# Three folded pairs per slot in the attention row-maximum ring, with in-place folding and reordered slot work

A Trainium2 kernel in raw Bass, reviewed for correctness before it was run.

## The reference

~~~python
import numpy as np
import jax
import jax.numpy as jnp
def _softmax(x, axis=-1):
    return jax.nn.softmax(x, axis=axis)
def _gelu(x):
    return jax.nn.gelu(x, approximate=True)
def _silu(x):
    return jax.nn.silu(x)
def _sigmoid(x):
    return jax.nn.sigmoid(x)
def _layernorm(x, axis=-1, eps=1e-05):
    m = jnp.mean(x, axis=axis, keepdims=True)
    v = jnp.var(x, axis=axis, keepdims=True)
    return (x - m) / jnp.sqrt(v + eps)
def _scatter_add(tgt, idx, src, axis=0):
    return tgt.at[idx].add(src)
def _segment_sum(src, seg, n):
    return jax.ops.segment_sum(src, seg, n)
kernel_name = 'mk_adaln_d1_jaxref_r4_2e6611'
def setup_inputs(seed: int=0):
    np.random.seed(seed)
    _w = jnp.asarray
    def _L0_attn_setup():
        import jax, jax.numpy as jnp
        import numpy as np
        DIM = 256
        NUM_HEADS = 16
        HD = DIM // NUM_HEADS
        ROPE_DIM = 64
        ROPE_BASE = 10000.0
        def _apply_rope(t):
            D = t.shape[-1]
            N = t.shape[2]
            pos = jnp.arange(N, dtype=t.dtype)
            inv = 1.0 / ROPE_BASE ** (jnp.arange(0, D, 2, dtype=t.dtype) / D)
            freqs = pos[:, None] * inv[None, :]
            cos = jnp.cos(freqs)[None, None]
            sin = jnp.sin(freqs)[None, None]
            e = t[..., 0::2]
            o = t[..., 1::2]
            eo = e * cos - o * sin
            oo = e * sin + o * cos
            return jnp.stack([eo, oo], axis=-1).reshape(t.shape)
        key = jax.random.key(seed)
        ks = jax.random.split(key, 5)
        B, N = (2, 512)
        s = 0.02
        return {'x': jax.random.normal(ks[0], (B, N, DIM), dtype=jnp.float32), 'qkv_w': jax.random.normal(ks[1], (3 * DIM, DIM), dtype=jnp.float32) * s, 'qkv_b': jax.random.normal(ks[2], (3 * DIM,), dtype=jnp.float32) * s, 'proj_w': jax.random.normal(ks[3], (DIM, DIM), dtype=jnp.float32) * s, 'proj_b': jax.random.normal(ks[4], (DIM,), dtype=jnp.float32) * s}
    _L0_attn_in = _L0_attn_setup()
    def _L0_ffn_setup():
        import jax, jax.numpy as jnp
        import numpy as np
        H = 256
        M = 128
        E = 16
        TOP_K = 4
        N_GROUP = 4
        TOPK_GROUP = 2
        SCALE = 2.5
        B, S = (2, 256)
        def _gate(x2d, gate_kernel, gate_bias):
            n = x2d.shape[0]
            logits = jnp.dot(x2d.astype(jnp.float32), gate_kernel.astype(jnp.float32))
            scores = jax.nn.sigmoid(logits)
            scores_for_choice = scores + gate_bias
            group_scores = scores_for_choice.reshape(n, N_GROUP, E // N_GROUP)
            top2 = jax.lax.top_k(group_scores, k=2)[0]
            group_sum = jnp.sum(top2, axis=-1)
            group_idx = jax.lax.top_k(group_sum, k=TOPK_GROUP)[1]
            group_mask = jnp.zeros_like(group_sum).at[jnp.arange(n)[:, None], group_idx].set(1.0)
            score_mask = jnp.repeat(group_mask[:, :, None], E // N_GROUP, axis=2).reshape(n, E)
            masked_scores = jnp.where(score_mask > 0, scores_for_choice, 0.0)
            topk_weight, topk_idx = jax.lax.top_k(masked_scores, k=TOP_K)
            topk_weight = topk_weight / (jnp.sum(topk_weight, axis=-1, keepdims=True) + 1e-20)
            topk_weight = topk_weight * SCALE
            return (topk_idx, topk_weight)
        key = jax.random.key(seed)
        ks = jax.random.split(key, 9)
        sc_h = 1.0 / np.sqrt(H)
        sc_m = 1.0 / np.sqrt(M)
        return {'hidden_states': jax.random.normal(ks[0], (B, S, H), jnp.float32), 'gate_kernel': jax.random.normal(ks[1], (H, E), jnp.float32) * sc_h, 'gate_bias': jax.random.normal(ks[2], (E,), jnp.float32) * 0.01, 'w_gate': jax.random.normal(ks[3], (E, H, M), jnp.float32) * sc_h, 'w_up': jax.random.normal(ks[4], (E, H, M), jnp.float32) * sc_h, 'w_down': jax.random.normal(ks[5], (E, M, H), jnp.float32) * sc_m, 'sw_gate': jax.random.normal(ks[6], (H, 2 * M), jnp.float32) * sc_h, 'sw_up': jax.random.normal(ks[7], (H, 2 * M), jnp.float32) * sc_h, 'sw_down': jax.random.normal(ks[8], (2 * M, H), jnp.float32) * (1.0 / np.sqrt(2 * M))}
    _L0_ffn_in = _L0_ffn_setup()
    _L0_c = _w((lambda *s: np.random.randn(*s).astype(np.float32) * 0.05)(16, 256))
    _L0_wmod = _w((lambda *s: np.random.randn(*s).astype(np.float32) * 0.05)(256, 6 * 256) * 256 ** (-0.5))
    _d = {'L0_attn_x': _L0_attn_in['x'], 'L0_attn_qkv_w': _L0_attn_in['qkv_w'], 'L0_attn_qkv_b': _L0_attn_in['qkv_b'], 'L0_attn_proj_w': _L0_attn_in['proj_w'], 'L0_attn_proj_b': _L0_attn_in['proj_b'], 'L0_ffn_gate_kernel': _L0_ffn_in['gate_kernel'], 'L0_ffn_gate_bias': _L0_ffn_in['gate_bias'], 'L0_ffn_w_gate': _L0_ffn_in['w_gate'], 'L0_ffn_w_up': _L0_ffn_in['w_up'], 'L0_ffn_w_down': _L0_ffn_in['w_down'], 'L0_ffn_sw_gate': _L0_ffn_in['sw_gate'], 'L0_ffn_sw_up': _L0_ffn_in['sw_up'], 'L0_ffn_sw_down': _L0_ffn_in['sw_down'], 'L0_c': _L0_c, 'L0_wmod': _L0_wmod}
    _x0 = _d['L0_attn_x']
    _d['L0_attn_x'] = jax.random.normal(jax.random.fold_in(jax.random.key(seed), 1), (16, 512, 256), dtype=_x0.dtype)
    del _x0
    return _d
def reference(L0_attn_x, L0_attn_qkv_w, L0_attn_qkv_b, L0_attn_proj_w, L0_attn_proj_b, L0_ffn_gate_kernel, L0_ffn_gate_bias, L0_ffn_w_gate, L0_ffn_w_up, L0_ffn_w_down, L0_ffn_sw_gate, L0_ffn_sw_up, L0_ffn_sw_down, L0_c, L0_wmod):
    def _L0_attn_ref(x, qkv_w, qkv_b, proj_w, proj_b):
        import jax, jax.numpy as jnp
        import numpy as np
        DIM = 256
        NUM_HEADS = 16
        HD = DIM // NUM_HEADS
        ROPE_DIM = 64
        ROPE_BASE = 10000.0
        def _apply_rope(t):
            D = t.shape[-1]
            N = t.shape[2]
            pos = jnp.arange(N, dtype=t.dtype)
            inv = 1.0 / ROPE_BASE ** (jnp.arange(0, D, 2, dtype=t.dtype) / D)
            freqs = pos[:, None] * inv[None, :]
            cos = jnp.cos(freqs)[None, None]
            sin = jnp.sin(freqs)[None, None]
            e = t[..., 0::2]
            o = t[..., 1::2]
            eo = e * cos - o * sin
            oo = e * sin + o * cos
            return jnp.stack([eo, oo], axis=-1).reshape(t.shape)
        B, N, C = x.shape
        H, D = (NUM_HEADS, HD)
        scale = D ** (-0.5)
        qkv = x @ qkv_w.T + qkv_b
        qkv = qkv.reshape(B, N, 3, H, D).transpose(2, 0, 3, 1, 4)
        q, k, v = (qkv[0], qkv[1], qkv[2])
        q = jnp.concatenate([_apply_rope(q[..., :ROPE_DIM]), q[..., ROPE_DIM:]], axis=-1)
        k = jnp.concatenate([_apply_rope(k[..., :ROPE_DIM]), k[..., ROPE_DIM:]], axis=-1)
        attn = jnp.einsum('bhnd,bhmd->bhnm', q, k) * scale
        attn = jax.nn.softmax(attn, axis=-1)
        out = jnp.einsum('bhnm,bhmd->bhnd', attn, v)
        out = out.transpose(0, 2, 1, 3).reshape(B, N, C)
        return out @ proj_w.T + proj_b
    def _L0_ffn_ref(hidden_states, gate_kernel, gate_bias, w_gate, w_up, w_down, sw_gate, sw_up, sw_down):
        import jax, jax.numpy as jnp
        import numpy as np
        H = 256
        M = 128
        E = 16
        TOP_K = 4
        N_GROUP = 4
        TOPK_GROUP = 2
        SCALE = 2.5
        B, S = (2, 256)
        def _gate(x2d, gate_kernel, gate_bias):
            n = x2d.shape[0]
            logits = jnp.dot(x2d.astype(jnp.float32), gate_kernel.astype(jnp.float32))
            scores = jax.nn.sigmoid(logits)
            scores_for_choice = scores + gate_bias
            group_scores = scores_for_choice.reshape(n, N_GROUP, E // N_GROUP)
            top2 = jax.lax.top_k(group_scores, k=2)[0]
            group_sum = jnp.sum(top2, axis=-1)
            group_idx = jax.lax.top_k(group_sum, k=TOPK_GROUP)[1]
            group_mask = jnp.zeros_like(group_sum).at[jnp.arange(n)[:, None], group_idx].set(1.0)
            score_mask = jnp.repeat(group_mask[:, :, None], E // N_GROUP, axis=2).reshape(n, E)
            masked_scores = jnp.where(score_mask > 0, scores_for_choice, 0.0)
            topk_weight, topk_idx = jax.lax.top_k(masked_scores, k=TOP_K)
            topk_weight = topk_weight / (jnp.sum(topk_weight, axis=-1, keepdims=True) + 1e-20)
            topk_weight = topk_weight * SCALE
            return (topk_idx, topk_weight)
        orig_shape = hidden_states.shape
        x = hidden_states.reshape(-1, orig_shape[-1])
        topk_idx, topk_weight = _gate(x, gate_kernel, gate_bias)
        onehot = (topk_idx[:, :, None] == jnp.arange(E)[None, None, :]).astype(topk_weight.dtype)
        combine = jnp.einsum('nke,nk->ne', onehot, topk_weight)
        g = jnp.einsum('nh,ehm->enm', x, w_gate)
        u = jnp.einsum('nh,ehm->enm', x, w_up)
        inter = jax.nn.silu(g) * u
        y_e = jnp.einsum('enm,emh->enh', inter, w_down)
        y = jnp.einsum('ne,enh->nh', combine, y_e)
        shared = jnp.dot(jax.nn.silu(jnp.dot(x, sw_gate)) * jnp.dot(x, sw_up), sw_down)
        return (y + shared).reshape(orig_shape)
    x = L0_attn_x
    mod = (_silu(L0_c) @ L0_wmod).reshape(L0_c.shape[0], 6, 1, -1)
    sa, ca, ga, sb, cb, gb = (mod[:, 0], mod[:, 1], mod[:, 2], mod[:, 3], mod[:, 4], mod[:, 5])
    ga = (2 * (ga >= 0) - 1) * jnp.maximum(jnp.abs(ga), 0.25)
    gb = (2 * (gb >= 0) - 1) * jnp.maximum(jnp.abs(gb), 0.25)
    h = _layernorm(x, axis=-1) * (1 + ca) + sa
    x = x + ga * _L0_attn_ref(h, L0_attn_qkv_w, L0_attn_qkv_b, L0_attn_proj_w, L0_attn_proj_b)
    h = _layernorm(x, axis=-1) * (1 + cb) + sb
    x = x + gb * _L0_ffn_ref(h, L0_ffn_gate_kernel, L0_ffn_gate_bias, L0_ffn_w_gate, L0_ffn_w_up, L0_ffn_w_down, L0_ffn_sw_gate, L0_ffn_sw_up, L0_ffn_sw_down)
    return x
_drawn_inputs = setup_inputs
def setup_inputs(seed=0):
    import zlib
    import numpy as np
    out = dict(_drawn_inputs(seed))
    spreads = {}
    factors = {'L0_attn_qkv_w': 8.0,
     'L0_attn_qkv_b': 7.368,
     'L0_attn_proj_w': 6.954,
     'L0_attn_proj_b': 12.203}
    for name, (base, spread) in spreads.items():
        noise = np.random.default_rng([zlib.crc32(name.encode()), seed]).standard_normal(out[name].shape)
        drawn = base * np.exp(spread * noise) if base else spread * noise
        out[name] = jnp.asarray(drawn.astype(out[name].dtype))
    for name, factor in factors.items():
        out[name] = (out[name] * factor).astype(out[name].dtype)
    return out
~~~

## The kernel before

This version passed the check below.

Parts that the change does not touch are left out, as marked.

~~~python
from contextlib import ExitStack
import numpy as np
import concourse.bass as bass
from concourse import mybir
F32 = mybir.dt.float32
F32R = mybir.dt.float32r
BF16 = mybir.dt.bfloat16
ALU = mybir.AluOpType
ACT = mybir.ActivationFunctionType
AX = mybir.AxisListType
P = 128
NB, N, C = 16, 512, 256
H, HD = 16, 16
HALF = HD // 2
E, M = 16, 128
SLOTS = E + 2
TT = N // P
CT = C // P
Q4 = H // 4
LN_EPS = 1e-5
TOPK_EPS = 1e-20
ROUTE_SCALE = 2.5
GATE_MIN = 0.25
SM_SCALE = float(HD) ** -0.5
CONST_DMAS = 11
SENTINEL = -3.0e38
Q_PART = (0, 0, 1, 1, 0, 2)
K_PART = (0, 1, 0, 1, 2, 0)
GROUPS = len(Q_PART)
ROWS = GROUPS * HD
SHIFT_ROWS = 2
SA, CA, GA, GPB, SB, CB, GB = range(0, 14, 2)
MODS = 14
PAIRS = H * TT // 2
RING = PAIRS + 2
TILES = H * TT
GRP = TILES // 4
LN_STEPS = 3 * TT + 1
ROPE_STEPS = 12
PART_STEPS = 8
NORM_STEPS = 4
RT_STEPS = 32
STACK_DMAS = 2 * 2 * GROUPS
SHARED = SLOTS - E
MAX_SLOTS = range(1, 8)
EXP_GROUPS = {8: 4, 9: 3, 10: 3, 11: 3, 12: 3}
FOLDED = 2
FOLD_SLOTS = MAX_SLOTS[:-1]
ROWS_SLOT = MAX_SLOTS[-1] + 1
FOLD_STEPS = 5
LOAD_X = 3
LN1_STATS, LN1_ROWS, LN1_TURN, LN1_SPLIT = 9, 10, 11, 12
TAIL = 13
VW = HD + 1
def build(nc, x, cT, wmod, wqkv, qkb, vb, pw, pb, gk, gb, wffn, cosT, sinT, ident_in, tri_in, out):
    ctx = ExitStack()
    with ctx:
        def sb(name, shape, dt=F32):
            return ctx.enter_context(nc.sbuf_tensor(name, shape, dt))
        def sem(name):
            return ctx.enter_context(nc.semaphore(name))
        wgu_hi = sb("wgu_hi", [P, SLOTS, 2, CT, M], F32R)
        wgu_lo = sb("wgu_lo", [P, SLOTS, 2, CT, M], BF16)
        wd_hi = sb("wd_hi", [P, SLOTS, C], F32R)
        wd_lo = sb("wd_lo", [P, SLOTS, C], BF16)
        wqkv_hi = sb("wqkv_hi", [P, CT, 3 * C], F32R)
        wqkv_lo = sb("wqkv_lo", [P, CT, 3 * C], BF16)
        pw_s = sb("pw_s", [P, Q4, C])
# ... lines 69 to 97 left out
        in_lo = sb("in_lo", [P, N], F32R)
        mx = sb("mx", [P, TILES])
        m12 = sb("m12", [P, 2, 2, 32], BF16)
        mT = sb("mT", [32, 2, 2, P], BF16)
        st1, st2 = sb("st1", [P, TT, 6]), sb("st2", [P, TT, 6])
        mv1, mv2 = sb("mv1", [P, TT, 2]), sb("mv2", [P, TT, 2])
        ve1, ve2 = sb("ve1", [P, TT]), sb("ve2", [P, TT])
        rstd1, rstd2 = sb("rstd1", [P, TT]), sb("rstd2", [P, TT])
        rv = sb("rv", [P, TT, E])
        cd = nc.dram_tensor("combine_rows", [E, N], F32, kind="Internal").ap()
        S4 = ctx.enter_context(nc.psum_tensor("S4", [P, 4, N], F32))
        S = [S4[:, i, :] for i in range(4)]
        G = ctx.enter_context(nc.psum_tensor("G", [P, N], F32))
        U = ctx.enter_context(nc.psum_tensor("U", [P, N], F32))
        Y = [ctx.enter_context(nc.psum_tensor(f"Y{i}", [P, N], F32)) for i in range(2)]
        O = S[3]
        wmod_v = qs[:, :, :].rearrange("p h n -> p (h n)").bitcast(F32)[:, 0:CT * 6 * C] \
            .rearrange("p (c n) -> p c n", c=CT)
        ptf = pt[:, :, :, :].rearrange("p a b n -> p (a b) n")
        wqkv_v = pt[:, :, :, :].rearrange("p a b n -> p (a b n)")[:, 0:CT * 3 * C] \
            .rearrange("p (c n) -> p c n", c=CT)
        parts = [ptf[:, 3 * t:3 * t + 3, :].rearrange("p a n -> p (a n)").bitcast(BF16)
                 .rearrange("p (j r n) -> p j r n", j=3, r=2) for t in range(2)]
        tiles_b = [ptf[:, 2 * i:2 * i + 2, :].rearrange("p a n -> p (a n)").bitcast(BF16)
                   .rearrange("p (j n) -> p j n", n=N) for i in range(2)]
        folds = [ptf[:, 4 + i, :].bitcast(BF16)[:, 0:2 * FOLDED * (N >> i + 1)]
                 .rearrange("p (j n) -> p j n", j=2 * FOLDED) for i in range(4)]
        rope_a, rope_b = (ptf[:, 6, :], ptf[:, 7, :]), nrm[:, :]
        v_heads = [v_s[:, t, 0:H * VW].rearrange("p (h d) -> p h d", h=H) for t in range(TT)]
        scratch = on[:, :, :].rearrange("p q n -> p (q n)")
        at = [0]
        def cut(*shape):
            n = int(np.prod(shape))
            v = scratch[:, at[0]:at[0] + n]
            at[0] += n
            names = "abc"[:len(shape)]
            return v.rearrange(f"p ({' '.join(names)}) -> p {' '.join(names)}",
                               **dict(zip(names[1:], shape[1:]))) if len(shape) > 1 else v
        rp, rq = cut(4 * TT, 2), cut(4 * TT, 2)
        rs_ = cut(5, 4 * TT)
        rk = cut(2, 16 * TT)
        rw, rr = cut(TT, E + 4), cut(TT, E + 4)
        r8 = cut(TT, 8)
        rsel = cut(TT, E)
        rsum = cut(3, TT)
        comb = cut(TT, E)
        c_raw = hf[:, 0, 0:CT * NB]
        c_tanh, c_silu = nrm[:, 0:CT * NB], nrm[:, CT * NB:2 * CT * NB]
# ... lines 146 to 148 left out
        def upper(ap):
            return ap.bitcast(BF16)[:, 1::2]
        s_const = sem("s_const")
        s_wmod, s_wq, s_x0 = sem("s_wmod"), sem("s_wq"), sem("s_x0")
# ... lines 153 to 176 left out
        s_rd = sem("s_rd")
        s_fo = sem("s_fo")
        s_mm = sem("s_mm")
        s_mrow = [sem("s_mrow0"), sem("s_mrow1")]
# ... lines 181 to 194 left out
        s_cb = [sem(f"s_cb{i}") for i in range(3)]
        cb_uses = [len(range(i, E, 3)) for i in range(3)]
        s_g, s_u = sem("s_g"), sem("s_u")
        s_th = sem("s_th")
        s_ih = sem("s_ih")
        s_fd = sem("s_fd")
        s_fp = sem("s_fp")
        s_dn = sem("s_dn")
        s_ye = sem("s_ye")
        s_yt = sem("s_yt")
        s_ya = sem("s_ya")
        s_out = sem("s_out")
        s_x2 = sem("s_x2")
        def later(b):
            return not isinstance(b, int) or b > 0
        x_t = x.rearrange("b (t p) c -> b p t c", p=P)
        out_t = out.rearrange("b (t p) c -> b p t c", p=P)
        ring_of, folded = {}, {}
        start = 0
        for e in MAX_SLOTS:
            rows = 0 if e == MAX_SLOTS[4] else None
            if e in FOLD_SLOTS:
                direct = list(range(start, start + (3 if rows is None else 2)))
                start = direct[-1] + 1
                folded[e] = [("pair", start), ("pair", start + 1)]
                start += FOLDED
                items = [("pair", k) for k in direct]
                if rows is not None:
                    items.insert(1, ("rows", rows))
                ring_of[e] = [items[0], folded[e][0], items[1], folded[e][1], items[2]]
            else:
                ring_of[e] = [("pair", k) for k in range(start, PAIRS)]
        ring_of[ROWS_SLOT] = [("rows", 1)]
        ring = [item for items in ring_of.values() for item in items]
        ring_at = {item: i for i, item in enumerate(ring)}
        assert len(ring) == RING and len(ring_at) == RING
        by_act = [any(item in pairs for pairs in folded.values()) for item in ring]
        nth = [by_act[:i + 1].count(by_act[i]) for i in range(RING)]
        ring_act, ring_dve = by_act.count(True), by_act.count(False)
        steps_of_folds = FOLD_STEPS * len(FOLD_SLOTS)
        def maxima_of(e):
            own = [item for item in ring_of[e] if item not in folded.get(e, [])]
            return own[0:2] + [("fold", e - 1)] * (e - 1 in folded) + own[2:]
        half_done = {}
        for e in MAX_SLOTS:
            for item in maxima_of(e):
                pairs = [k for _, k in folded[item[1]]] if item[0] == "fold" else [item[1]] * (item[0] == "pair")
                for k in pairs:
                    half_done[k // (PAIRS // 2)] = item
        groups_of = {}
        start = 0
        for e, groups in EXP_GROUPS.items():
            groups_of[e] = list(range(start, start + groups))
            start += groups
        assert start == GRP
        rows_slot = [next(e for e in ring_of if ("rows", k) in ring_of[e]) for k in range(2)]
        block = ctx.enter_context(nc.Block())
        @block.sync
        def _(sp):
            def load_cb(f, x):
                if x < 3:
                    last = max(k for k in range(E) if k % 3 == x)
                    if later(f):
                        sp.wait_ge(s_fp, 2 * SLOTS * (f - 1) + 2 * (SHARED + last) + 1)
                else:
                    sp.wait_ge(s_fp, 2 * SLOTS * f + 2 * (SHARED + x - 3) + 1)
                sp.dma_start(cb[:, x % 3, :], cd[x, :].partition_broadcast(P)).then_inc(s_cb[x % 3], 16)
            def shift_rows(b, half):
                sp.wait_ge(s_rd, ring_dve * b + nth[ring_at[("rows", half)]])
                for part in range(SHIFT_ROWS):
                    dst = qs[ROWS + part:ROWS + part + 1, half * 8:half * 8 + 8, :] \
                        .rearrange("o h n -> o (h n)").rearrange("o (r q) -> o r q", q=P)
                    sp.dma_start(dst, mT[:, half, part, :]).then_inc(s_mrow[half], 16)
            def stack(n, t):
                for r in range(2):
                    sp.wait_ge(s_pp, PART_STEPS * n + 4 * t + 3 + r)
                    for g in range(GROUPS):
                        row = g * HD + r * HALF
                        dst = (qs, ks)[t][row:row + HALF, :, :]
                        src = parts[t][:, (Q_PART, K_PART)[t][g], r, :]
                        sp.dma_start(dst, src).then_inc(s_stk, 16)
            def load_x_ln(b, first):
                if first:
                    sp.wait_ge(s_ht1, 2)
                else:
                    sp.wait_ge(s_x2, 16 * b)
                    sp.nop(nofuse=True)
                sp.dma_start(xa[:, :, :], x_t[b + 1]).then_inc(s_xln, 16)
            def load_x_res(b, last):
                if last:
                    sp.wait_ge(s_x2, 16 * b)
                    sp.nop(nofuse=True)
                else:
                    sp.wait_ge(s_ht1, 2 * b + 4)
                    sp.nop(nofuse=True)
# ... lines 290 to 294 left out
            def keep_residual(b, first):
                if first:
                    sp.wait_ge(s_wlo, 2 * SLOTS)
                else:
                    sp.wait_ge(s_out, 16 * b)
                    sp.nop(nofuse=True)
# ... lines 301 to 314 left out
            def iteration(b, first=False, last=False):
                f = b - 1
                for e in range(0 if first else 1, SLOTS):
                    if e == rows_slot[0] + 1:
                        shift_rows(b, 0)
# ... lines 320 to 329 left out
                    if e == LN1_TURN:
                        load_x_res(b, last)
                    if e == TAIL and not last:
                        stack(b + 1, 0)
                    if e == TAIL + 1 and not last:
                        stack(b + 1, 1)
                combine_rows(b)
# ... lines 337 to 341 left out
            sp.dma_start(wmod_v, wmod.rearrange("(c p) n -> p c n", p=P)).then_inc(s_wmod, 16)
            for dst, src in ((c_raw.rearrange("p (c b) -> p c b", c=CT), cT.rearrange("(c p) b -> p c b", p=P)),
                             (ident[:, :], ident_in), (cos_s[:, :], cosT), (sin_s[:, :], sinT),
                             (gk_s[:, :, :], gk.rearrange("(c p) e -> p c e", p=P)),
# ... lines 346 to 348 left out
                             (qkb_s[:, :], qkb), (pb_s[:, :], pb), (pw_s[:, :, :], pw)):
                sp.dma_start(dst, src).then_inc(s_const, 16)
            stack(0, 0)
            stack(0, 1)
# ... lines 353 to 361 left out
        def _(pool):
            def combine(f, e):
                pool.wait_ge(s_fd, 2 * SLOTS * f + 2 * e + 1)
                if e < SHARED:
                    pool.nop(nofuse=True)
                    pool.tensor_scalar(ff[:, e % 2, :], ff[:, e % 2, :], 0.5, None,
                                       ALU.mult).then_inc(s_fp, 1)
                else:
                    x = e - SHARED
                    pool.wait_ge(s_cb[x % 3], 16 * cb_uses[x % 3] * f + 16 * (x // 3 + 1))
                    pool.tensor_tensor(ff[:, e % 2, :], ff[:, e % 2, :], cb[:, x % 3, :],
                                       ALU.mult).then_inc(s_fp, 1)
            def in_low(f, e):
                pool.wait_ge(s_ih, SLOTS * f + e + 1)
                if e or later(f):
                    pool.wait_ge(s_dn, SLOTS * f + e)
                pool.tensor_tensor(in_lo[:, :], ff[:, e % 2, :], in_hi[:, :].bitcast(F32),
                                   ALU.subtract).then_inc(s_fp, 1)
            def remainders(n, t, which):
                for r in range(2):
                    k = PART_STEPS * n + 4 * t + 2 * which + r
                    pool.wait_ge(s_pa, k + 1)
                    dst = rope_a[r] if which == 0 else parts[t][:, 2, r, :]
                    pool.tensor_tensor(dst, rope_a[r], parts[t][:, which, r, :], ALU.subtract).then_inc(s_pp, 1)
            def rstd(n, s_ln, ve, r, s_r):
                pool.wait_ge(s_ln, LN_STEPS * n + 2 * TT + 1)
# ... lines 388 to 401 left out
            def iteration(b, first=False, last=False):
                f = b - 1
                for e in range(0 if first else 1, SLOTS):
                    if first:
                        weights_lo(e)
# ... lines 407 to 410 left out
                    if not last:
                        if e == LN1_ROWS:
                            rstd(b + 1, s_ln1, ve1, rstd1, s_rstd1)
                        if e == TAIL:
                            remainders(b + 1, 0, 0)
                        if e == TAIL + 1:
                            remainders(b + 1, 1, 1)
                    if not first:
                        in_low(f, e)
                    if not last:
                        if e == TAIL:
                            remainders(b + 1, 0, 1)
                            remainders(b + 1, 1, 0)
                    if e == TAIL + 1:
                        rstd(b, s_ln2, ve2, rstd2, s_rstd2)
                combine(b, 0)
# ... lines 427 to 437 left out
                combine(NB - 1, e)
                in_low(NB - 1, e)
        @block.scalar
        def _(act):
            def mod(b, k):
                return modB[:, bass.ds(b * MODS + k, 1)]
            def gate_tanh(f, e):
                act.wait_ge(s_g, SLOTS * f + e + 1)
                if e >= 2 or later(f):
                    act.wait_ge(s_fp, 2 * SLOTS * f + 2 * e - 2)
                act.activation(ff[:, e % 2, :], G[:, :], ACT.Tanh, scale=0.5).then_inc(s_th, 1)
            def in_high(f, e):
                act.wait_ge(s_fd, 2 * SLOTS * f + 2 * e + 2)
                if e or later(f):
                    act.wait_ge(s_dn, SLOTS * f + e)
                act.activation(in_hi[:, :], ff[:, e % 2, :], ACT.Copy).then_inc(s_ih, 1)
            def copy_pair(b, e, j):
                slot = FOLD_SLOTS.index(e)
                i = ring_at[folded[e][j]]
                act.wait_ge(s_smx, RING * b + i + 1)
                if slot >= 2:
                    act.wait_ge(s_fo, steps_of_folds * b + FOLD_STEPS * (slot - 2) + 1)
                lo = 2 if i % 2 == 0 else 0
                act.activation(tiles_b[slot % 2][:, 2 * j:2 * j + 2, :], S4[:, lo:lo + 2, :],
                               ACT.Copy).then_inc(s_ra, 1)
            def exp_group(b, g):
                for j in range(4):
                    s = 4 * g + j
                    act.wait_ge(s_st, TILES * b + s + 1)
                    if j == 0 and g >= 2:
                        act.wait_ge(s_pv, GRP * b + g - 1)
                    act.activation(pt[:, g % 2, j, :], S[s % 3], ACT.Exp, scale=SM_SCALE).then_inc(s_ex, 1)
            def h_evac(n, banks, s_ht, s_he, scale, bias):
                for c in range(CT):
                    act.wait_ge(s_ht, 2 * n + 2)
                    act.activation(hf[:, c, :], banks[c], ACT.Identity, scale=mod(n, scale + c),
                                   bias=mod(n, bias + c)).then_inc(s_he, 1)
            def part_copies(n, t, which):
                for r in range(2):
                    if which == 0:
                        act.wait_ge(s_rope, ROPE_STEPS * n + 6 * t + 3 * (r + 1))
                    else:
                        act.wait_ge(s_pp, PART_STEPS * n + 4 * t + r + 1)
                    act.activation(parts[t][:, which, r, :], rope_a[r], ACT.Copy).then_inc(s_pa, 1)
            def proj_evac(b, c):
                act.wait_ge(s_pj, 2 * b + c + 1)
                act.activation(hf[:, c, :], S[2 + c], ACT.Identity, scale=mod(b, GA + c),
                               bias=mod(b, GPB + c)).then_inc(s_ae, 1)
            def logits_copy(b):
                act.wait_ge(s_lg, 2 * b + 1)
                act.copy(nrm[0:E, :], S[2][0:E, :]).then_inc(s_la, 1)
# ... lines 489 to 514 left out
            def iteration(b, first=False, last=False):
                f = b - 1
                for e in range(0 if first else 1, SLOTS):
                    if e == LN1_TURN and not last:
                        h_evac(b + 1, (G[:, :], U[:, :]), s_ht1, s_he1, CA, SA)
                    gs = groups_of.get(e, [])
                    if e == LN1_TURN:
                        for g in gs[0:1]:
                            exp_group(b, g)
                    if first:
                        weights_hi(e)
                    else:
                        gate_tanh(f, e)
                    for j in range(len(folded.get(e, []))):
                        copy_pair(b, e, j)
                    for g in gs[1:3] if e == LN1_TURN else gs[0:3]:
                        exp_group(b, g)
                    if e == TAIL and not last:
                        part_copies(b + 1, 0, 0)
                    if e == TAIL + 1 and not last:
                        part_copies(b + 1, 1, 1)
                    if e == SLOTS - 1:
                        h_high(b, first)
                    if not first:
                        in_high(f, e)
                    if e == TAIL + 3:
                        logits_copy(b)
                    for g in gs[3:]:
                        exp_group(b, g)
                    if e == TAIL:
                        if not last:
                            part_copies(b + 1, 0, 1)
                        proj_evac(b, 0)
                        if not last:
                            part_copies(b + 1, 1, 0)
                        proj_evac(b, 1)
                    if e == TAIL + 2:
                        h_evac(b, S[2:4], s_ht2, s_he2, CB, SB)
                    if e == TAIL + 3:
                        router_tanh(b)
                if not first:
                    y_evac(f, b + 1)
                gate_tanh(b, 0)
                combine_copy(b)
                in_high(b, 0)
            act.wait_ge(s_const, 16 * CONST_DMAS)
            act.activation(c_tanh, c_raw, ACT.Tanh, scale=0.5).then_inc(s_cact, 1)
            act.wait_ge(s_pre, PRE_STEPS)
# ... lines 563 to 575 left out
        def _(pe):
            def split_mm(out_ap, w_hi, w_lo, x_hi, x_lo, first, last):
                pe.matmul(out_ap, w_hi, x_hi, start=first, stop=False)
                pe.matmul(out_ap, w_hi, x_lo, start=False, stop=False)
                return pe.matmul(out_ap, w_lo, upper(x_hi), start=False, stop=last)
            def gate(f, e, turned=False):
                if e == 0:
                    pe.wait_ge(s_hs2[0], f + 1)
                    pe.wait_ge(s_hs2[1], f + 1)
                if e or later(f):
                    pe.wait_ge(s_fd, 2 * SLOTS * f + 2 * e - 1)
                if e == LN1_TURN and turned:
# ... lines 588 to 592 left out
            def up(f, e):
                if e or later(f):
                    pe.wait_ge(s_fd, 2 * SLOTS * f + 2 * e)
                for c in range(CT):
# ... lines 597 to 599 left out
            def down(f, e, halves=range(CT)):
                for c in halves:
# ... lines 602 to 606 left out
                    if c == CT - 1:
                        mm.then_inc(s_dn, 1)
            def max_item(b, item):
                kind, k = item
                i = ring_at[item]
                banks = (S[2], S[3]) if i % 2 == 0 else (S[0], S[1])
                if i >= 2:
                    if by_act[i - 2]:
                        pe.wait_ge(s_ra, ring_act * b + nth[i - 2])
                    else:
                        pe.wait_ge(s_rd, ring_dve * b + nth[i - 2])
                elif i == 0:
                    pe.wait_ge(s_stk, 16 * STACK_DMAS * (b + 1))
                else:
                    pe.wait_ge(s_vb, TT * (b + 1))
                    if later(b):
                        pe.wait_ge(s_ce, b)
                        pe.wait_ge(s_ya, 2 * b)
                if kind == "pair":
                    for j in range(2):
                        h, q = divmod(2 * k + j, TT)
                        mm = pe.matmul(banks[j], qs[0:ROWS, h, q * P:(q + 1) * P], ks[0:ROWS, h, :],
                                       start=True, stop=True)
                    mm.then_inc(s_smx, 1)
                else:
                    pe.wait_ge(s_mm, 4 * b + 2 * k + 2)
                    for part in range(2):
# ... lines 634 to 653 left out
            def times_v(b, g, heads=range(4)):
# ... lines 655 to 664 left out
                if 3 in heads:
                    mm.then_inc(s_pv, 1)
            def h_transposes(src, banks, s_ht):
                for c in range(CT):
                    for t in range(TT):
                        mm = pe.transpose(banks[c][:, t * P:(t + 1) * P], src[:, t, c * P:(c + 1) * P], ident[:, :])
                    mm.then_inc(s_ht, 1)
            def qk(n, t):
                if t == 0:
                    pe.wait_ge(s_hs1, 4 * n + 4)
                else:
                    pe.wait_ge(s_rope, ROPE_STEPS * n + 6)
                for r in range(2):
# ... lines 678 to 694 left out
            def projection(b, c):
# ... lines 696 to 700 left out
                mm.then_inc(s_pj, 1)
            def back_transposes(src, banks, s_t):
                for t in range(TT):
                    for c in range(CT):
                        o = (t % 2) * C + c * P
                        mm = pe.transpose(banks[t // 2][:, o:o + P], src[:, c, t * P:(t + 1) * P], ident[:, :])
                    if t % 2:
                        mm.then_inc(s_t, 1)
# ... lines 709 to 724 left out
            def iteration(b, first=False, last=False):
                f = b - 1
                for e in range(0 if first else 1, SLOTS):
                    items = ring_of.get(e, [])
                    gs = groups_of.get(e, [])
                    if e == LN1_TURN and not last:
# ... lines 731 to 736 left out
                    if not first:
                        gate(f, e, turned=not last)
                    if e != LN1_TURN or last:
                        for g in gs[0:1]:
                            scores_times_v(b, g)
                    for item in items[0:1]:
                        max_item(b, item)
                    if e == TAIL:
                        times_v(b, GRP - 1)
                        if not last:
                            qk(b + 1, 0)
                    if not first:
                        up(f, e)
                    if e == TAIL + 2 and not last:
                        v_proj(b + 1)
                    for item in items[1:2]:
                        max_item(b, item)
                    for g in gs[1:2]:
                        scores_times_v(b, g)
                    if not first:
                        down(f, e - 1, range(CT)[0:1])
                    if e == TAIL + 3:
                        logits(b)
                    for item in items[2:3]:
                        max_item(b, item)
                    for g in gs[2:3]:
                        scores_times_v(b, g)
                    if not first:
                        down(f, e - 1, range(CT)[1:])
                    for item in items[3:]:
                        max_item(b, item)
                    for g in gs[3:]:
                        scores_times_v(b, g)
                    if e == TAIL:
                        projection(b, 0)
                        if not last:
                            qk(b + 1, 1)
                        projection(b, 1)
                    if e == TAIL + 1:
                        pe.wait_ge(s_ae, 2 * b + 2)
                        back_transposes(hf, S[2:4], s_at)
                    if e == TAIL + 2:
                        pe.wait_ge(s_ln2, LN_STEPS * (b + 1))
                        h_transposes(hft, S[2:4], s_ht2)
                    if e == TAIL + 3:
                        logit_transposes(b)
                if not first:
                    down(f, SLOTS - 1)
                gate(b, 0)
                if not last:
                    pe.wait_ge(s_vb, TT * (b + 2))
                combine_transposes(b)
                up(b, 0)
                if not first:
                    y_back(f, b + 1)
            def y_back(f, combines):
                pe.wait_ge(s_ce, combines)
                pe.wait_ge(s_ye, 2 * f + 2)
                back_transposes(hf, S[0:2], s_yt)
            pe.wait_ge(s_wmod, 16)
            pe.wait_ge(s_pre, SILU_STEPS)
            for k in range(6 * CT):
                for c in range(CT):
                    mm = pe.matmul(S[2][:, k * NB:(k + 1) * NB], wmod_v[:, c, k * P:(k + 1) * P],
                                   c_silu[:, c * NB:(c + 1) * NB], start=(c == 0), stop=(c == CT - 1))
            mm.then_inc(s_modp, 1)
            pe.wait_ge(s_ln1, LN_STEPS)
            h_transposes(xa, S[0:2], s_ht1)
            pe.wait_ge(s_pre, PRE_STEPS)
            qk(0, 0)
# ... lines 807 to 813 left out
            for e in range(1, SLOTS):
                gate(f, e)
                up(f, e)
                down(f, e - 1)
# ... lines 818 to 820 left out
        def _(dve):
# ... lines 822 to 825 left out
            def times_up(f, e):
                dve.wait_ge(s_u, SLOTS * f + e + 1)
                dve.wait_ge(s_fp, 2 * SLOTS * f + 2 * e + 1)
                dve.tensor_tensor(ff[:, e % 2, :], ff[:, e % 2, :], U[:, :], ALU.mult).then_inc(s_fd, 1)
            def max_item(b, item):
                kind, k = item
                if kind == "fold":
                    return fold(b, k)
                i = ring_at[item]
                lo = 2 if i % 2 == 0 else 0
                dve.wait_ge(s_smx, RING * b + i + 1)
                if kind == "rows":
                    src = S[3].bitcast(BF16)[0:32, 0:2 * P]
                    dve.tensor_copy(mT[:, k, :, :].rearrange("r a q -> r (a q)"), src).then_inc(s_rd, 1)
                    return
                dve.tensor_reduce(mx[:, 2 * k:2 * k + 2], S4[:, lo:lo + 2, :], AX.X, ALU.max,
                                  negate=True).then_inc(s_rd, 1)
                for half in range(2):
                    if half_done[half] == item:
                        dve.wait_ge(s_rd, ring_dve * b + nth[i])
                        split_maxima(b, half)
            def fold(b, e):
                slot = FOLD_SLOTS.index(e)
                k = steps_of_folds * b + FOLD_STEPS * slot
                src = tiles_b[slot % 2]
                dve.wait_ge(s_ra, ring_act * b + FOLDED * (slot + 1))
                for step, dst in enumerate(folds):
                    n = N >> step + 1
                    if step:
                        dve.wait_ge(s_fo, k + step)
                    dve.tensor_tensor(dst, src[:, :, 0:n], src[:, :, n:2 * n], ALU.max).then_inc(s_fo, 1)
                    src = dst
                dve.wait_ge(s_fo, k + len(folds))
                first = folded[e][0][1]
                dve.tensor_reduce(mx[:, 2 * first:2 * (first + FOLDED)], src, AX.X, ALU.max,
                                  negate=True).then_inc(s_fo, 1)
                for half in range(2):
                    if half_done[half] == ("fold", e):
                        dve.wait_ge(s_fo, k + FOLD_STEPS)
                        split_maxima(b, half)
            def split_maxima(b, half):
                m = mx[:, 32 * half:32 * half + 32]
                dve.tensor_copy(m12[:, half, 0, :], m).then_inc(s_mm, 1)
                dve.wait_ge(s_mm, 4 * b + 2 * half + 1)
                dve.tensor_tensor(m12[:, half, 1, :], m, m12[:, half, 0, :], ALU.subtract).then_inc(s_mm, 1)
            def norm(b, quad):
                k = NORM_STEPS * Q4 * b + NORM_STEPS * quad
                dve.wait_ge(s_pv, GRP * b + 4 * quad + 4)
                if quad:
                    dve.wait_ge(s_nm, k)
                elif later(b):
                    dve.wait_ge(s_cdw, 16 * b)
                else:
                    dve.wait_ge(s_rope, ROPE_STEPS)
                dve.transpose(nrm[:, :], O).then_inc(s_nm, 1)
                by_token = nrm[:, :].rearrange("p (k d) -> p k d", d=32)
# ... lines 882 to 888 left out
            def ln_stats(n, st, mv, ve, s_ln):
# ... lines 890 to 895 left out
                dve.wait_ge(s_ln, LN_STEPS * n + 2 * TT)
                dve.tensor_scalar(ve[:, :], mv[:, :, 1], LN_EPS, None, ALU.add).then_inc(s_ln, 1)
            def ln_rows(n, dst, mv, r, s_ln, s_r):
                dve.wait_ge(s_r, n + 1)
                for t in range(TT):
                    dve.tensor_scalar(dst[:, t, :], xa[:, t, :], mv[:, t, 0:1], r[:, t:t + 1],
                                      ALU.subtract, ALU.mult).then_inc(s_ln, 1)
            def split_h1(n):
# ... lines 904 to 962 left out
            def group_scores(b):
# ... lines 964 to 972 left out
                p2, q2 = rp, rq
                count(dve.tensor_tensor(p2, v4[:, :, 0:2], v4[:, :, 2:4], ALU.max))
                step(dve.tensor_tensor(q2, v4[:, :, 0:2], v4[:, :, 2:4], ALU.min))
                count(dve.tensor_tensor(top, p2[:, :, 0], p2[:, :, 1], ALU.max))
                count(dve.tensor_tensor(mid, p2[:, :, 0], p2[:, :, 1], ALU.min))
                step(dve.tensor_tensor(low, q2[:, :, 0], q2[:, :, 1], ALU.max))
                step(dve.tensor_tensor(mid, mid, low, ALU.max))
                step(dve.tensor_tensor(gs, top, mid, ALU.add))
            def group_ranks(b):
# ... lines 982 to 985 left out
                other = gs3.unsqueeze(2).broadcast_to([P, TT, 4, 4])
                own = gs3.unsqueeze(3).broadcast_to([P, TT, 4, 4])
                gt = rk[:, 0, :].rearrange("p (t a b) -> p t a b", a=4, b=4)
                eq = rk[:, 1, :].rearrange("p (t a b) -> p t a b", a=4, b=4)
                count(dve.tensor_tensor(gt, other, own, ALU.is_gt))
                step(dve.tensor_tensor(eq, other, own, ALU.is_equal))
                eq2 = rk[:, 1, :].rearrange("p (t a) -> p t a", t=TT)
                step(dve.tensor_tensor(eq2, eq2, tri[:, :].unsqueeze(1).broadcast_to([P, TT, 16]), ALU.mult))
                step(dve.tensor_tensor(rk[:, 0, :], rk[:, 0, :], rk[:, 1, :], ALU.add))
                step(dve.tensor_reduce(rank, rk[:, 0, :].rearrange("p (a b) -> p a b", b=4), AX.X, ALU.add))
                step(dve.tensor_scalar(rank, rank, 1.5, None, ALU.is_lt))
                step(dve.tensor_tensor(rw[:, :, 0:E].rearrange("p t (g k) -> p t g k", k=4),
                                       rv[:, :, :].rearrange("p t (g k) -> p t g k", k=4),
                                       rank.rearrange("p (t g) -> p t g", g=4).unsqueeze(3)
                                       .broadcast_to([P, TT, 4, 4]), ALU.mult))
            def pick_experts(b):
# ... lines 1002 to 1005 left out
                for t in range(TT):
                    count(dve.max(r8[:, t, :], rw[:, t, 0:E]))
                dve.wait_ge(s_rt, RT_STEPS * b + done[0])
                step(dve.memset(r8[:, :, 4:8], SENTINEL))
# ... lines 1010 to 1014 left out
                step(dve.tensor_tensor(rsel[:, :, :], rsel[:, :, :], rw[:, :, 0:E], ALU.mult))
                step(dve.tensor_reduce(rsum[:, 0, :], rsel[:, :, :], AX.X, ALU.add))
                step(dve.tensor_scalar(rsum[:, 1, :], rsum[:, 0, :], TOPK_EPS, None, ALU.add))
                step(dve.reciprocal(rsum[:, 2, :], rsum[:, 1, :]))
# ... lines 1019 to 1126 left out
SILU_STEPS = 7
PRE_STEPS = SILU_STEPS + 2 + 6 + 10 + 1
# ... lines 1129 to 1152 left out
def kernel(**inputs):
# ... lines 1154 to 1157 left out
    args = {k: nc.dram_tensor(k, v.shape, F32, kind="ExternalInput").ap() for k, v in arrays.items()}
    out = nc.dram_tensor("out", (NB, N, C), F32, kind="ExternalOutput").ap()
# ... lines 1160 to 1163 left out
~~~

## The change

The change moves more of the row-maximum work off direct PSUM reductions. In each of six slots ScalarE now copies three score pairs to bf16 instead of two, and VectorE folds all six tiles together. Folding runs in place inside `tiles_b`, so the separate `folds` planes go away and each tile buffer can grow to three planes of `pt`. The last fold is queued after the last direct reductions of its slot. `logits_copy` and `gate(b, 0)` move ahead of `in_high` and the final `down`, so that ScalarE and TensorE wait less.

~~~diff
--- before.py
+++ after.py
@@ -43,9 +43,9 @@
 STACK_DMAS = 2 * 2 * GROUPS
 SHARED = SLOTS - E
 MAX_SLOTS = range(1, 8)
 EXP_GROUPS = {8: 4, 9: 3, 10: 3, 11: 3, 12: 3}
-FOLDED = 2
+FOLDED = 3
 FOLD_SLOTS = MAX_SLOTS[:-1]
 ROWS_SLOT = MAX_SLOTS[-1] + 1
 FOLD_STEPS = 5
 LOAD_X = 3
@@ -117,12 +117,10 @@
         wqkv_v = pt[:, :, :, :].rearrange("p a b n -> p (a b n)")[:, 0:CT * 3 * C] \
             .rearrange("p (c n) -> p c n", c=CT)
         parts = [ptf[:, 3 * t:3 * t + 3, :].rearrange("p a n -> p (a n)").bitcast(BF16)
                  .rearrange("p (j r n) -> p j r n", j=3, r=2) for t in range(2)]
-        tiles_b = [ptf[:, 2 * i:2 * i + 2, :].rearrange("p a n -> p (a n)").bitcast(BF16)
+        tiles_b = [ptf[:, FOLDED * i:FOLDED * (i + 1), :].rearrange("p a n -> p (a n)").bitcast(BF16)
                    .rearrange("p (j n) -> p j n", n=N) for i in range(2)]
-        folds = [ptf[:, 4 + i, :].bitcast(BF16)[:, 0:2 * FOLDED * (N >> i + 1)]
-                 .rearrange("p (j n) -> p j n", j=2 * FOLDED) for i in range(4)]
         rope_a, rope_b = (ptf[:, 6, :], ptf[:, 7, :]), nrm[:, :]
         v_heads = [v_s[:, t, 0:H * VW].rearrange("p (h d) -> p h d", h=H) for t in range(TT)]
         scratch = on[:, :, :].rearrange("p q n -> p (q n)")
         at = [0]
@@ -213,16 +211,13 @@
         start = 0
         for e in MAX_SLOTS:
             rows = 0 if e == MAX_SLOTS[4] else None
             if e in FOLD_SLOTS:
-                direct = list(range(start, start + (3 if rows is None else 2)))
-                start = direct[-1] + 1
-                folded[e] = [("pair", start), ("pair", start + 1)]
+                own = [("pair", start), ("rows", rows) if rows is not None else ("pair", start + 1)]
+                start += sum(kind == "pair" for kind, _ in own)
+                folded[e] = [("pair", start + j) for j in range(FOLDED)]
                 start += FOLDED
-                items = [("pair", k) for k in direct]
-                if rows is not None:
-                    items.insert(1, ("rows", rows))
-                ring_of[e] = [items[0], folded[e][0], items[1], folded[e][1], items[2]]
+                ring_of[e] = [own[0], folded[e][0], own[1]] + folded[e][1:]
             else:
                 ring_of[e] = [("pair", k) for k in range(start, PAIRS)]
         ring_of[ROWS_SLOT] = [("rows", 1)]
         ring = [item for items in ring_of.values() for item in items]
@@ -233,9 +228,10 @@
         ring_act, ring_dve = by_act.count(True), by_act.count(False)
         steps_of_folds = FOLD_STEPS * len(FOLD_SLOTS)
         def maxima_of(e):
             own = [item for item in ring_of[e] if item not in folded.get(e, [])]
-            return own[0:2] + [("fold", e - 1)] * (e - 1 in folded) + own[2:]
+            own.insert(2 if e in folded else len(own), ("fold", e - 1))
+            return [item for item in own if item[0] != "fold" or item[1] in folded]
         half_done = {}
         for e in MAX_SLOTS:
             for item in maxima_of(e):
                 pairs = [k for _, k in folded[item[1]]] if item[0] == "fold" else [item[1]] * (item[0] == "pair")
@@ -455,9 +451,9 @@
                 slot = FOLD_SLOTS.index(e)
                 i = ring_at[folded[e][j]]
                 act.wait_ge(s_smx, RING * b + i + 1)
                 if slot >= 2:
-                    act.wait_ge(s_fo, steps_of_folds * b + FOLD_STEPS * (slot - 2) + 1)
+                    act.wait_ge(s_fo, steps_of_folds * b + FOLD_STEPS * (slot - 1))
                 lo = 2 if i % 2 == 0 else 0
                 act.activation(tiles_b[slot % 2][:, 2 * j:2 * j + 2, :], S4[:, lo:lo + 2, :],
                                ACT.Copy).then_inc(s_ra, 1)
             def exp_group(b, g):
@@ -534,12 +530,12 @@
                     if e == TAIL + 1 and not last:
                         part_copies(b + 1, 1, 1)
                     if e == SLOTS - 1:
                         h_high(b, first)
+                    if e == TAIL + 3:
+                        logits_copy(b)
                     if not first:
                         in_high(f, e)
-                    if e == TAIL + 3:
-                        logits_copy(b)
                     for g in gs[3:]:
                         exp_group(b, g)
                     if e == TAIL:
                         if not last:
@@ -779,11 +775,11 @@
                         pe.wait_ge(s_ln2, LN_STEPS * (b + 1))
                         h_transposes(hft, S[2:4], s_ht2)
                     if e == TAIL + 3:
                         logit_transposes(b)
+                gate(b, 0)
                 if not first:
                     down(f, SLOTS - 1)
-                gate(b, 0)
                 if not last:
                     pe.wait_ge(s_vb, TT * (b + 2))
                 combine_transposes(b)
                 up(b, 0)
@@ -846,19 +842,20 @@
                         split_maxima(b, half)
             def fold(b, e):
                 slot = FOLD_SLOTS.index(e)
                 k = steps_of_folds * b + FOLD_STEPS * slot
-                src = tiles_b[slot % 2]
+                tiles = tiles_b[slot % 2]
                 dve.wait_ge(s_ra, ring_act * b + FOLDED * (slot + 1))
-                for step, dst in enumerate(folds):
-                    n = N >> step + 1
+                n = N
+                for step in range(FOLD_STEPS - 1):
+                    n //= 2
                     if step:
                         dve.wait_ge(s_fo, k + step)
-                    dve.tensor_tensor(dst, src[:, :, 0:n], src[:, :, n:2 * n], ALU.max).then_inc(s_fo, 1)
-                    src = dst
-                dve.wait_ge(s_fo, k + len(folds))
+                    dve.tensor_tensor(tiles[:, :, 0:n], tiles[:, :, 0:n], tiles[:, :, n:2 * n],
+                                      ALU.max).then_inc(s_fo, 1)
+                dve.wait_ge(s_fo, k + FOLD_STEPS - 1)
                 first = folded[e][0][1]
-                dve.tensor_reduce(mx[:, 2 * first:2 * (first + FOLDED)], src, AX.X, ALU.max,
+                dve.tensor_reduce(mx[:, 2 * first:2 * (first + FOLDED)], tiles[:, :, 0:n], AX.X, ALU.max,
                                   negate=True).then_inc(s_fo, 1)
                 for half in range(2):
                     if half_done[half] == ("fold", e):
                         dve.wait_ge(s_fo, k + FOLD_STEPS)
~~~

## The check

The check is the build for the chip, then a run in the instruction-level simulator with its race detector on. The run must end, and the outputs must be finite and agree with the reference within bounds. The ways it can end:

A. it passes
B. a data race: two accesses to the same memory (SBUF, PSUM or DRAM) that nothing orders, a PSUM bank conflict among them
C. a semaphore race: a wait that different increments can meet, or an increment or clear that is not ordered with a wait and can change what the wait sees
D. deadlock or hang: instructions wait on each other for ever, whether the build finds the cycle, the simulator stops, or the run times out
E. NaN or inf turns up in an output or on the way
F. wrong values: finite, but they differ from the reference by more than the check allows
G. a read of memory that was never written or still holds another tile's data, or an access out of bounds
H. the build refuses the kernel: no space, an operand or instruction that the hardware rules do not allow, or a check of the builder such as low-precision accumulation
I. the chip stops the program with an error

## The review, before the run

**Ring bookkeeping.** Slots 1 to 6 become [own, fold, own, fold, fold], with pairs 0–4, 5–9, 10–14, 15–19, then 20, rows 0, 21–23, then 24–28. Slot 7 holds pairs 29–31 and slot 8 holds rows 1. The total is 34, equal to `RING`, with `ring_act` = 18 and `ring_dve` = 16. Each engine drains its items in ring order, so the `nth` waits hold. Rows 0 stays at index 22, and rows 1 at 33.

**Banks.** For pairs, `max_item` on PE, `copy_pair` and the VectorE reduction all choose banks from the parity of `i`. The wait on item i-2 picks `s_ra` or `s_rd` through `by_act`. Safe.

**Deadlock in the ring.** `copy_pair` j=2 needs ring position 4, which needs VectorE's second own item of the same slot. That needs `gate_tanh(e)`, `up(e)`, Pool's `combine(e)` and the first half of `down(f, e - 1)`, all issued earlier. The fold wait `FOLD_STEPS * (slot - 1)` concerns a fold that VectorE runs one slot earlier. No cycle.

**Fold.** The widths are 256, 128, 64 and 32, then a reduction over [P, 6, 32] into six columns of `mx`. `s_ra >= 18b + 3(slot+1)` covers all three copies. The Trainium skill page "VectorE: DVE Perf Modes" says a same-engine read-after-write needs a semaphore. Every step after the first waits on `s_fo`. `copy_pair` now correctly waits for the whole fold before reusing the buffer.

**`tiles_b` against `parts`.** Both occupy planes 0–2 and 3–5 of `ptf`. The stacking DMAs finish before PE's item 0 (`s_stk`), and ScalarE's copy follows through `s_smx`. Safe.

**Maxima halves.** `half_done` becomes fold 3 and fold 6. Waiting for the end of the fold also covers earlier reductions on the in-order VectorE queue. Rows 1 waits on `s_mm`, so it follows fold 6.

**Reordering.** `logits_copy` needs `logits(b)`, which needs `down(f, 15)` and not `in_high(f, 16)`. `gate(b, 0)` needs `h_high`, which ScalarE issues before `in_high(f, 17)`, and the old `silu` read of G. No visible wait needs `down(f, 17)` first.

**Numerics.** The maxima only shift the softmax, so bf16 rounding of more pairs cancels.

**Least trusted: slot 7 into slot 8, plane 3 of `pt`.** `maxima_of(7)` used to be [29, 30, fold 6, 31]. It is now [29, 30, 31, fold 6], from `own.insert(2 if e in folded else len(own), ...)`. Fold 6 has slot index 5, so it uses `tiles_b[1]`, now planes 3, 4 and 5, which it reads and writes.

In slot 8, `exp_group(b, 0)` writes `pt[:, 0, 0..3, :]`, which is planes 0–3. Its only wait is on `s_st`. PE issues the group 0 scores ahead of rows 1 (`gs[0:1]` comes before `items[0:1]`), so they cannot inherit order from `s_mm`.

Scores 0–2 need S[0..2] free, meaning the reductions of pairs 30 and 31. Score 3 reuses S[0] after exp 0. Formerly pair 31's `s_rd` also proved fold 6 finished. Now pair 31 completes before fold 6 starts.

Exp 3 therefore writes plane 3 while VectorE may be folding there. Planes 0–2 belong to fold 5 and are ordered. Planes 4–7 belong to group 1, after rows 1, and are ordered too.

In later iterations `in_high(f, 7)` makes ScalarE wait for `times_up(7)`, which may cover fold 6 depending on hidden VectorE order. In the first iteration there is no `in_high`, and `weights_hi` has no evident VectorE dependency. Only a wait inside the omitted scores code that covers fold 6, on `s_fo` or `s_mm`, would close this. Such a wait would have been redundant before, and would cancel the benefit of moving the fold last.

Chances: A 0.27, B 0.60, C 0.02, D 0.05, E 0.01, F 0.02, G 0.01, H 0.02, I 0.00.

Forecast: B

## The result

The version failed with a data race.

~~~text
RaceCondition: Single-core race (core 0)
WRITE(pt) without proper synchronization with prior op READ(pt) which is DVE instruction #102, but this WRITE is only synchronized with DVE instructions through #101.
Prior Instruction I-5805 : DVE TensorTensor wait:S[s_ra]>=18 out=[dt.bfloat16@pt_set+3072:[[8192, 128], [512, 6], [1, 256]]] in=[dt.bfloat16@pt_set+3072:[[8192, 128], [512, 6], [1, 256]], dt.bfloat16@pt_set+3328:[[8192, 128], [512, 6], [1, 256]]] op=AluOpType.max  update:S[s_fo]++1
Current Instruction I-1164 : ACT Activation wait:S[s_st]>=4 out=[dt.float32@pt_set+1536:[[4096, 128], [1, 512]]] in=[dt.float32@S4_set:[[2048, 128], [1, 512]], 0, 0.25, 0] func=ActivationFunctionType.Exp  update:S[s_ex]++1
~~~

## The repair

A later version passed the same check. Against the failing version:

~~~diff
--- before.py
+++ after.py
@@ -112,20 +112,20 @@
         Y = [ctx.enter_context(nc.psum_tensor(f"Y{i}", [P, N], F32)) for i in range(2)]
         O = S[3]
         wmod_v = qs[:, :, :].rearrange("p h n -> p (h n)").bitcast(F32)[:, 0:CT * 6 * C] \
             .rearrange("p (c n) -> p c n", c=CT)
         ptf = pt[:, :, :, :].rearrange("p a b n -> p (a b) n")
         wqkv_v = pt[:, :, :, :].rearrange("p a b n -> p (a b n)")[:, 0:CT * 3 * C] \
             .rearrange("p (c n) -> p c n", c=CT)
         parts = [ptf[:, 3 * t:3 * t + 3, :].rearrange("p a n -> p (a n)").bitcast(BF16)
                  .rearrange("p (j r n) -> p j r n", j=3, r=2) for t in range(2)]
-        tiles_b = [ptf[:, FOLDED * i:FOLDED * (i + 1), :].rearrange("p a n -> p (a n)").bitcast(BF16)
-                   .rearrange("p (j n) -> p j n", n=N) for i in range(2)]
+        tiles_b = [ptf[:, i:i + FOLDED, :].rearrange("p a n -> p (a n)").bitcast(BF16)
+                   .rearrange("p (j n) -> p j n", n=N) for i in (0, 8 - FOLDED)]
         rope_a, rope_b = (ptf[:, 6, :], ptf[:, 7, :]), nrm[:, :]
         v_heads = [v_s[:, t, 0:H * VW].rearrange("p (h d) -> p h d", h=H) for t in range(TT)]
         scratch = on[:, :, :].rearrange("p q n -> p (q n)")
         at = [0]
         def cut(*shape):
             n = int(np.prod(shape))
             v = scratch[:, at[0]:at[0] + n]
             at[0] += n
             names = "abc"[:len(shape)]
@@ -454,18 +454,20 @@
                 if slot >= 2:
                     act.wait_ge(s_fo, steps_of_folds * b + FOLD_STEPS * (slot - 1))
                 lo = 2 if i % 2 == 0 else 0
                 act.activation(tiles_b[slot % 2][:, 2 * j:2 * j + 2, :], S4[:, lo:lo + 2, :],
                                ACT.Copy).then_inc(s_ra, 1)
             def exp_group(b, g):
                 for j in range(4):
                     s = 4 * g + j
                     act.wait_ge(s_st, TILES * b + s + 1)
+                    if j == 0 and g == 1:
+                        act.wait_ge(s_fo, steps_of_folds * (b + 1))
                     if j == 0 and g >= 2:
                         act.wait_ge(s_pv, GRP * b + g - 1)
                     act.activation(pt[:, g % 2, j, :], S[s % 3], ACT.Exp, scale=SM_SCALE).then_inc(s_ex, 1)
             def h_evac(n, banks, s_ht, s_he, scale, bias):
                 for c in range(CT):
                     act.wait_ge(s_ht, 2 * n + 2)
                     act.activation(hf[:, c, :], banks[c], ACT.Identity, scale=mod(n, scale + c),
                                    bias=mod(n, bias + c)).then_inc(s_he, 1)
             def part_copies(n, t, which):
~~~

## Which parts matter

Each of these was run through the same check:

- only the part of the repair at lines 121 to 122 (from `tiles_b = [ptf[:, FOLDED * i:FOLDED * (i + 1), :].rearrange("p a n -> `) of the failing version: passed the check
- only the part of the repair at lines 463 to 463 (from `if j == 0 and g >= 2:`) of the failing version: failed with a data race, as before

## Why

The fault comes from a changed order, on planes set by a changed layout. The new `tiles_b` takes planes `FOLDED * i:FOLDED * (i + 1)` of `ptf`, so `tiles_b[1]` lies on planes 3, 4 and 5. The new `maxima_of` inserts the fold with `own.insert(2 if e in folded else len(own), ("fold", e - 1))`, so slot 7 runs pairs 29, 30, 31 and then fold 6. Before the change that slot ran 29, 30, fold 6, 31. By the code the new order alone would have been enough, though this was not run: the old `tiles_b[1]`, on planes 2 and 3, also met group 0's writes.

The message names exactly these accesses.
- **The prior instruction** waits for `s_ra` >= 18. That is `ring_act * b + FOLDED * (slot + 1)` = 18·0 + 3·6, which gives iteration 0 and slot index 5, so fold 6. Its 256-wide halves mark the first fold step. Offset 3072 in bf16 is 1536 in fp32, the start of plane 3.
- **The current instruction** waits for `s_st` >= 4. That is `TILES * b + s + 1` with b = 0 and s = 3, so group 0, j = 3. It writes 512 fp32 elements from 1536, which is all of plane 3.

What orders the two? `exp_group` has no wait on `s_fo`, and its `s_pv` wait starts only at g = 2, so inside it everything rests on `s_st`. In slot 8 TensorE issues the group 0 scores before rows 1, the item that waits on `s_mm`. By the visible code the scores therefore prove at most that the S banks were free, which means that pairs 30 and 31 had been reduced.

In the old order the reduction of pair 31 stood behind fold 6, so that proof covered the fold. In the new order pair 31 stands in front of it. "Synchronized with DVE instructions through #101", with the fold at #102, is what this ordering would give. The body of the scores code and VectorE's slot loop are left out above, so the numbers 101 and 102 cannot be counted independently.

The repair that decides is the layout line, `for i in (0, 8 - FOLDED)`. It puts the second buffer on planes 5, 6 and 7. Run alone, it passed.

It is a real cure:
- Group 0 writes planes 0 to 3 and now meets only `tiles_b[0]`. The last user of that buffer is fold 5, queued before the direct reductions of slot 7.
- Group 1 writes planes 4 to 7 and does meet fold 6. Its scores follow rows 1 in TensorE's order, and rows 1 waits for `s_mm` >= 4b + 4. The fourth increment of an iteration comes from `split_maxima(b, 1)`, which runs after `dve.wait_ge(s_fo, k + FOLD_STEPS)`.

The added wait, `if j == 0 and g == 1:` on `s_fo`, has nothing to do with this fault. Run alone it failed with a data race as before, because the racing write belongs to group 0 and comes earlier on ScalarE. With the new layout it repeats an order that `s_mm` already gives.

The other edits (`logits_copy` and `gate(b, 0)` moved earlier, in-place folding, the `slot - 1` wait) remain in the version that passed.

Not settled: whether the race would also exist for b >= 1, where `in_high` adds a wait through VectorE. Also not run: restoring fold 6 ahead of pair 31, or an `s_fo` wait in group 0. By the visible code either would also order the pair.

## On a chip

Yes, it could do harm. The Trainium skill's page "Trainium Architecture — The Big Picture" says that engines run independently and that unsynchronised access to the same memory is a real hazard. By the code, either the fold would read exponentials as bf16 scores of its first folded pair, or it would overwrite part of the fourth exponential tile before `times_v` uses it; whether the two overlap in time on a chip is not shown.

## The review in hindsight

The review named the right letter and the right pair of instructions: fold 6 on planes 3 to 5 against exp 3 of group 0 in the first iteration.

Two steps decided it. The first was to write out `maxima_of(7)` before and after, as "[29, 30, fold 6, 31]" and "[29, 30, 31, fold 6]". The second was to ask what the `s_st` wait proves, with the answer "Now pair 31 completes before fold 6 starts."

It also separated group 0 from group 1 correctly: "Planes 4–7 belong to group 1, after rows 1, and are ordered too." The run of the layout line alone, which moves fold 6 wholly into group 1's planes and passes, agrees with that.

The remaining doubt was placed on the omitted scores code, and that was the right place for it. No real flaw shows in the decisive argument.

## What to carry to other kernels

When work is moved later in an engine's queue, list every access that was ordered only because a later instruction on that queue signalled, and see whether that signal now comes too early. When an aliased buffer grows, map its new range onto every other user of the memory, plane by plane. In this kernel a wait added to the wrong group left the race in place, while moving the buffer to planes whose next writer was already ordered removed it.
